# A change to a kernel

A Trainium2 kernel in raw Bass. Each change is traced through the code before it is run; then its result is given, and at the end why.

## The inputs

From the reference program:

~~~python
kernel_name = 'mk_prb_d1_jaxref_r4_49d362'
~~~

The reference program's inputs, by name, type and shape:

~~~text
L0_attn_x: float32 [4, 512, 512]
L0_attn_Win: float32 [2048, 512]
L0_attn_Wconv: float32 [1024, 1, 4]
L0_attn_bconv: float32 [1024]
L0_attn_Wx: float32 [160, 1024]
L0_attn_Wdt: float32 [1024, 128]
L0_attn_bdt: float32 [1024]
L0_attn_Wout: float32 [512, 1024]
L0_attn_A_log: float32 [1024, 16]
L0_attn_D: float32 [1024]
L0_ffn_w_gating: float32 [2, 512, 2048]
L0_ffn_w_linear: float32 [2048, 512]
~~~

## The kernel

This version passes the check below. Parts that the changes do not touch are left out, as marked.

~~~python
from contextlib import ExitStack
import concourse.bass as bass
from concourse import mybir
F32 = mybir.dt.float32
F32R = mybir.dt.float32r
BF16 = mybir.dt.bfloat16
FP8 = mybir.dt.float8e4
U8 = mybir.dt.uint8
ALU = mybir.AluOpType
ACT = mybir.ActivationFunctionType
P = 128
B, L, H = 4, 512, 512
DI, N, TAPS, R = 1024, 16, 4, 128
HID = 2048
T = B * L
HT = H // P
LT = L // P
KU = DI // P
# ... lines 19 to 21 left out
C_TAP, C_BCONV, C_BDT, C_D, NCOL = 0, 4, 5, 6, 7
CHUNK = 2048
CHUNKS = (2 * H // P * HID + HID // P * H) // CHUNK
CHUNKS_PER_B = CHUNKS // B
NS = 2
G = N // NS
G_AHEAD = G - 2
G_PER_B = G_AHEAD // (B - 1)
SLOTS = 4
# ... lines 31 to 50 stand in the diff
OUT_A_ADDED = {(5, 4): 0, (5, 15): 1, (6, 4): 2, (7, 4): 3}
LIN_COPIED = {(5, 15): 0, (6, 12): 1, (6, 15): 2, (7, 13): 3}
GELU_USED = (4, 4, 4, 4, 4)
BACK = 4
def build(nc, x, xT, win_hs, win_gate, wdt, wx, cols, alog, wffn, wout, outT):
    dram = [nc.dram_tensor(name, shape, dt, kind="Internal").ap() for name, shape, dt in (
        ("xnT_d", [B, P, HT * L], F32), ("xn8_d", [B, P, HT * L], U8), ("unit_d", [B * KU, P, 3 * L], F32),
        ("bc_d", [B, 2 * N, L], F32), ("w8_d", [CHUNKS, P, CHUNK], U8))]
    with ExitStack() as both:
        ident = both.enter_context(nc.sbuf_tensor("ident", [P, P], F32))
        neg_a = both.enter_context(nc.sbuf_tensor("neg_a", [P, KU, N], F32))
# ... lines 62 to 76 stand in the diff
        def ps(name, shape):
            return ctx.enter_context(nc.psum_tensor(name, shape, F32))
        def sem(name):
            return ctx.enter_context(nc.semaphore(name))
        x_rest = c_head
        stats = sb("stats", [P, LT, 6])
        moments = sb("moments", [P, LT, 2])
        vare, sd, rstd, newton = (sb(n, [P, LT]) for n in ("vare", "sd", "rstd", "newton"))
# ... lines 85 to 104 left out
        bc = sb("bc", [2 * N, L])
# ... lines 106 to 110 left out
        tp = [ps(f"tp{i}", [P, L]) for i in range(2)]
# ... lines 112 to 121 left out
        tp_ready, xnT_ready, xnT_stored = sem("tp_ready"), sem("xnT_ready"), sem("xnT_stored")
# ... lines 123 to 129 left out
        hsd_ready, hsd_stored = sem("hsd_ready"), [sem(f"hsd_stored{i}") for i in range(2)]
        ssm_copied, bc_stored = sem("ssm_copied"), sem("bc_stored")
        dt_mm, z_ready, exp_done, soft_ready = sem("dt_mm"), sem("z_ready"), sem("exp_done"), sem("soft_ready")
# ... lines 133 to 138 stand in the diff
            return tensor[bass.ds(n, 1), :, :].rearrange("o p n -> p (o n)")
        def run_batches(eng, body):
            with eng.Fori(0, B - 1) as b:
                body(b, False)
            body(B - 1, True)
        @block.sync
        def _(sp):
            def wait(semaphore, value):
                sp.wait_ge(semaphore, value)
                sp.sem_inc(waited, 1)
# ... lines 149 to 170 left out
            def body(b, last):
                def chunk(i):
                    c = b * CHUNKS_PER_B + i
                    wait(w8_ready, c + 1)
# ... lines 175 to 177 left out
                if last:
                    for i in range(2):
                        wait(hsd_stored[i], 16 * (B - 1) * (KU // 2) + 16)
                        wait(dt_du_stored[i], 16 * (B - 1) * (KU // DTS) + 16)
                    wait(win_split, KU)
                    wait(xn_used, B)
                wait(xnT_ready, b * HT + HT + 2)
                sp.dma_start(row(xnT_d, b), xnT[:, :, :].rearrange("p k l -> p (k l)")).then_inc(xnT_stored, 16)
                sp.dma_start(row(xn8_d, b), xn8[:, :, :].rearrange("p k l -> p (k l)")).then_inc(xn8_stored, 16)
                for k in range(KU):
                    if k % 3 == 0:
                        chunk(k // 3)
                    wait(hsd_ready, b * KU + k + 2)
                    sp.dma_start(row(unit_d, b * KU + k)[:, 2 * L:3 * L], hsd[:, k % 2, :]).then_inc(hsd_stored[k % 2], 16)
                    if last and k < G_AHEAD:
                        sp.dma_start(c_head[:, k * NS:(k + 1) * NS, :].rearrange("p n l -> p (n l)"),
                                     bc_d[0:1, N + k * NS:N + (k + 1) * NS, :].rearrange("o n l -> o (n l)").broadcast_to([P, NS * L])
                                     ).then_inc(c_loaded[k], 16)
                    elif last:
                        u = k - G_AHEAD
                        sp.dma_start(unit[:, u, :, :].rearrange("p w l -> p (w l)"), row(unit_d, u)).then_inc(unit_loaded[u], 16)
                wait(ssm_copied, b + 1)
                sp.dma_start(row(bc_d, b), bc[:, :]).then_inc(bc_stored, 16)
                if not last:
                    wait(bc_stored, 32)
                    first, states = b * (G_PER_B * NS), G_PER_B * NS
                    sp.dma_start(b_head[:, bass.ds(first, states), :].rearrange("p n l -> p (n l)"),
                                 bc_d[0:1, bass.ds(first, states), :].rearrange("o n l -> o (n l)").broadcast_to([P, states * L])
                                 ).then_inc(b_head_loaded, 16)
                for k in range(KU):
                    wait(du_ready, b * KU + k + 1 + KU)
# ... lines 209 to 211 left out
            for stored in (xnT_stored, xn8_stored, bc_stored):
                wait(stored, 16 * B + 16)
            wait(w8_stored, 16 * CHUNKS + 16)
            for stored in hsd_stored:
                wait(stored, 16 * B * (KU // 2) + 16)
            for stored in dt_du_stored:
                wait(stored, 16 * B * (KU // DTS) + 16)
        @block.gpsimd
        def _(pool):
            nc.gpsimd.memset(ident[:, :], 0.0).then_inc(ident_zero, 1)
# ... lines 222 to 230 left out
            def body(b, last):
# ... lines 232 to 235 left out
                for k in range(KU):
                    pool.wait_ge(dt_ready, b * KU + k + 1 + KU)
                    nc.gpsimd.tensor_tensor(dt_du[:, k % DTS, 1, :], dt_du[:, k % DTS, 0, :], hs[:, k, :], ALU.mult).then_inc(du_ready, 1)
            run_batches(pool, body)
        @block.vector
        def _(dve):
            LN_LINKS, CONV_LINKS = 7, TAPS - 2
            links = [0]
            def link(ins):
                links[0] += 1
                ins.then_inc(dve_done, 1)
                dve.wait_ge(dve_done, links[0])
            def statistics(x_tile):
                for t in range(LT):
                    ins = nc.vector.bn_stats(out=stats[:, t, :], in_=x_tile(t))
                link(ins)
                dve.sem_inc(waited, 1)
                for t in range(LT):
                    ins = nc.vector.bn_aggr(out=moments[:, t, :], in_=stats[:, t, :])
                link(ins)
                nc.vector.tensor_scalar(vare[:, :], moments[:, :, 1], EPS, None, ALU.add).then_inc(var_ready, 1)
            def normalise(b, x_tile):
# ... lines 258 to 263 left out
                for t in range(LT):
                    ins = nc.vector.tensor_scalar(xn[:, t, :], x_tile(t), moments[:, t, 0:1], rstd[:, t:t + 1],
                                                  ALU.subtract, ALU.mult)
                ins.then_inc(xn_ready, 1)
            def low_tiles(b, first, last):
                for h in range(first, last):
                    dve.wait_ge(xnT_ready, b * HT + h + 1 + 2)
                    nc.vector.tensor_tensor(xnT_lo[:, h, :], xnT[:, h, :], xnT_hi[:, h, :], ALU.subtract).then_inc(lo_ready, 1)
            dve.sem_inc(dt_ready, KU)
# ... lines 273 to 281 left out
            def convolve(b, k):
                dve.wait_ge(tap_ready, b * KU + k + 1)
                for back in range(1, TAPS):
                    ins = nc.vector.scalar_tensor_tensor(
# ... lines 286 to 290 left out
                ins.then_inc(conv_ready, 1)
            convolve(0, 0)
            dve.wait_ge(neg_a_ready, 1)
            nc.vector.tensor_scalar(neg_a[:, :, :], neg_a[:, :, :], -1.0, None, ALU.mult).then_inc(neg_a_ready, 1)
            dve.wait_ge(x_rest_loaded, 16 * (B - 1))
            def body(b, last):
# ... lines 297 to 299 left out
                for k in range(KU):
# ... lines 301 to 307 left out
                    if k in (1, 4, 7):
# ... lines 309 to 311 left out
                        dve.sem_inc(waited, 1)
# ... lines 313 to 316 left out
                def capped(k):
# ... lines 318 to 320 left out
                    nc.vector.tensor_scalar(soft[:, k % 3, :], z_bank[k % 3][:, :], cols_sb[:, k, C_BDT:C_BDT + 1], Z_CAP,
                                            ALU.add, ALU.min).then_inc(z_ready, 1)
# ... lines 323 to 326 left out
                for k in range(KU):
                    dve.wait_ge(soft_ready, b * KU + k + 1)
                    dve.wait_ge(dt_du_stored[k % DTS], b * (16 * KU // DTS) + 16 * (k // DTS) + 16)
                    nc.vector.scalar_tensor_tensor(
                        out=dt_du[:, k % DTS, 0, :], in0=z_bank[k % 3][:, :], scalar=cols_sb[:, k, C_BDT:C_BDT + 1],
                        in1=soft[:, k % 3, :], op0=ALU.add, op1=ALU.max).then_inc(dt_ready, 1)
# ... lines 333 to 338 left out
        def _(act):
            def copy_tiles(b, first, last):
                for h in range(first, last):
# ... lines 342 to 347 left out
                    nc.scalar.activation(xnT[:, h, :], tp[h % 2][:, :], ACT.Copy).then_inc(xnT_ready, 1)
# ... lines 349 to 351 left out
            act.sem_inc(xnT_ready, 2)
            act.sem_inc(ssm_summed, 2)
            act.sem_inc(du_ready, KU)
            act.sem_inc(hsd_ready, 1)
# ... lines 356 to 358 left out
            nc.scalar.activation(wx_hi[:, :, :], wx_sb, ACT.Copy).then_inc(wx_hi_ready, 1)
            def newest_tap(b, k):
# ... lines 361 to 363 left out
                nc.scalar.activation(conv[:, k % 2, :], proj[k % 3][:, :], ACT.Identity,
                                     bias=cols_sb[:, k, C_BCONV:C_BCONV + 1],
                                     scale=cols_sb[:, k, C_TAP + TAPS - 1:C_TAP + TAPS]).then_inc(tap_ready, 1)
            newest_tap(0, 0)
            act.wait_ge(alog_loaded, 16)
            nc.scalar.activation(neg_a[:, :, :], neg_a[:, :, :], ACT.Exp).then_inc(neg_a_ready, 1)
            def body(b, last):
# ... lines 371 to 376 left out
                def high_part(k):
                    act.wait_ge(hs_ready, b * KU + k + 1)
                    act.wait_ge(ssm_summed, b * KU + k + 1)
                    nc.scalar.activation(hs_hi[:, k % 2, :], hs[:, k, :], ACT.Copy).then_inc(hs_hi_ready, 1)
                def skip_term(k):
                    act.wait_ge(hs_ready, b * KU + k + 1)
                    act.wait_ge(hsd_stored[k % 2], b * (16 * KU // 2) + 16 * (k // 2) + 16)
                    nc.scalar.activation(hsd[:, k % 2, :], hs[:, k, :], ACT.Copy,
                                         scale=cols_sb[:, k, C_D:C_D + 1]).then_inc(hsd_ready, 1)
# ... lines 386 to 402 left out
                nc.scalar.activation(dtin[:, :], dt_ps[:, :], ACT.Copy)
                nc.scalar.activation(bc[:, :], bc_ps[0:2 * N, :], ACT.Copy).then_inc(ssm_copied, 1)
                nc.scalar.preload_act_table_set("natural_log_exp_and_others")
                if not last:
                    copy_tiles(b + 1, HT - 1, HT)
                skip_term(KU - 1)
                for k in range(KU):
                    act.wait_ge(z_ready, b * KU + k + 1)
                    nc.scalar.activation(soft[:, k % 3, :], soft[:, k % 3, :], ACT.Exp).then_inc(exp_done, 1)
                    act.wait_ge(exp_done, b * KU + k + 1)
# ... lines 413 to 418 stand in the diff
            def transposes(b, first, last):
                for h in range(first, last):
                    if h == 0:
                        pe.wait_ge(xn_ready, b + 1)
                    pe.wait_ge(xnT_ready, b * HT + h + 1)
                    for t in range(LT):
                        ins = nc.tensor.transpose(tp[h % 2][:, t * P:(t + 1) * P], xn[:, t, h * P:(h + 1) * P], ident[:, :])
                    ins.then_inc(tp_ready, 1)
            def products(bank, hi, lo, high, low, start, stop):
                nc.tensor.matmul(bank, hi, low, start=start, stop=False)
                nc.tensor.matmul(bank, lo, high, start=False, stop=False)
                return nc.tensor.matmul(bank, hi, high, start=False, stop=stop)
            def project(b, k):
                if k >= 3:
                    pe.wait_ge(conv_ready, b * KU + k - 2)
                if k == 0:
                    pe.wait_ge(xnT_ready, b * HT + HT + 2)
                    pe.wait_ge(lo_ready, b * HT + HT)
                pe.wait_ge(win_split, k + 1)
                for h in range(HT):
                    part = slice(h * P, (h + 1) * P)
                    ins = products(proj[k % 3][:, :], win_hi[:, k, part], win_lo[:, k, part], xnT_hi[:, h, :], xnT_lo[:, h, :],
                                   h == 0, h == HT - 1)
                    if k == 0 and h == 0:
                        ins.then_inc(xn_used, 1)
# ... lines 444 to 449 stand in the diff
            project(0, 1)
            pe.wait_ge(const_loaded, 32)
            pe.wait_ge(wx_split, 1)
            pe.wait_ge(wdt_loaded, 16)
            def body(b, last):
                def ssm_inputs(k):
# ... lines 456 to 460 left out
                    products(bc_ps[0:2 * N, :], wx_hi[:, k, R:], wx_lo[:, k, R:], high, low, k == 0, k == KU - 1
# ... lines 462 to 467 left out
                for k in range(2, KU):
                    project(b, k)
# ... lines 470 to 475 stand in the diff
                if not last:
                    transposes(b + 1, 2, 3)
                ssm_inputs(KU - 1)
                if not last:
                    transposes(b + 1, 3, 4)
                pe.wait_ge(ssm_copied, b + 1)
                for k in range(KU):
# ... lines 483 to 488 stand in the diff
    def group(first, name, h=0):
        for c in range(4):
            pieces[max(first + c, 0)].append((name, h, c))
    if k < FFN_UNITS:
        for i in range(2 * HIDS[k]):
            pieces[FFN[k] + i].append(("ffn", i, 0))
    if k < HT:
        group(OUT_B[k], "out_b", k)
# ... lines 497 to 502 stand in the diff
    order = []
    for k in range(KU):
        for pieces in pe_pieces(k):
            order += [(k, name, h) for name, h, c in pieces if c == 0]
    plan = {}
    for n, group in enumerate(order):
        twice = [(g, True, i) for i, g in enumerate(order)] + [(g, False, i) for i, g in enumerate(order[:n])]
        plan[group] = (n % BANKS, [(g, wrapped) for g, wrapped, i in reversed(twice) if i % BANKS == n % BANKS][:3])
# ... lines 511 to 517 stand in the diff
            return ctx.enter_context(nc.sbuf_tensor(name, shape, dt))
        def ps(name, shape):
            return ctx.enter_context(nc.psum_tensor(name, shape, F32))
        def sem(name):
            return ctx.enter_context(nc.semaphore(name))
        b_all = [b_head[:, g * NS:(g + 1) * NS, :] for g in range(G_AHEAD)]
        b_all += [sb(f"b_all{g}", [P, NS, L])[:, :, :] for g in range(G_AHEAD, G)]
        c_all = [c_head[:, g * NS:(g + 1) * NS, :] for g in range(G_AHEAD)]
        c_all += [sb(f"c_all{g}", [P, NS, L])[:, :, :] for g in range(G_AHEAD, G)]
# ... lines 527 to 535 left out
        dbu = sb("dbu", [P, DBUS, L])
        prod = sb("prod", [P, PRODS, L])
        hp = sb("hp", [P, HPS, L])
        gate_bf = sb("gate_bf", [P, MOST, L], BF16)
        up_bf = sb("up_bf", [P, MOST, L], BF16)
        act8 = sb("act8", [P, HID // P, L], U8)
        ffn_bf = sb("ffn_bf", [P, HT, L], BF16)
# ... lines 543 to 548 stand in the diff
        last_banks = [mm[0], mm[1], da[0], da[1]]
        wout_loaded, wlin_loaded = sem("wout_loaded"), sem("wlin_loaded")
        b_loaded = [sem(f"b_loaded{g}") for g in range(G)]
# ... lines 552 to 554 left out
        acc_loaded = [sem(f"acc_loaded{h}") for h in range(HT)]
        out_stored = [sem(f"out_stored{h}") for h in range(HT)]
        da_ready, dbu_ready, scanned = sem("da_ready"), sem("dbu_ready"), sem("scanned")
# ... lines 558 to 563 stand in the diff
        act_bf_ready, act8_ready = sem("act_bf_ready"), sem("act8_ready")
        lin_mm, lin_copied = sem("lin_mm"), sem("lin_copied")
        out_a_mm, out_a_added = sem("out_a_mm"), sem("out_a_added")
        out_b_mm, out_b_added = sem("out_b_mm"), sem("out_b_added")
        waited = sem("waited_b")
        block = ctx.enter_context(nc.Block())
        def ffn_groups(b, k):
            return b * (2 * HID // P) + 2 * sum(HIDS[:k])
        def wffn_loads(b, k):
            return b * (16 * sum(HIDS[k % 2::2])) + 16 * sum(HIDS[k % 2:k + 1:2])
        def bank_read(b, k, name, at):
            if name == "ffn":
                return ffn_copied, ffn_groups(b, k) + at + 1
            if name == "gate":
# ... lines 578 to 588 stand in the diff
            for k in range(HT):
                body(0, k, True)
            with eng.Fori(0, B - 1) as b:
# ... lines 592 to 595 left out
            for k in range(HT, KU):
                body(B - 1, k, False)
        def row(tensor, n):
            return tensor[bass.ds(n, 1), :, :].rearrange("o p n -> p (o n)")
        @block.sync
        def _(sp):
            def wait(semaphore, value):
                sp.wait_ge(semaphore, value)
                sp.sem_inc(waited, 1)
            def load_unit(u, slot):
                sp.dma_start(unit[:, slot, :, :].rearrange("p w l -> p (w l)"), row(unit_d, u)).then_inc(unit_loaded[slot], 16)
            def load_wgate(k):
                sp.dma_start(wgate[:, k % 2, :], win_gate[k]).then_inc(wgate_loaded[k % 2], 16)
            def load_states(b, g, all_, first, loaded):
                src = bc_d[bass.ds(b, 1), first + g * NS:first + (g + 1) * NS, :].rearrange("o n l -> o (n l)")
                sp.dma_start(all_[g][:, :, :].rearrange("p n l -> p (n l)"),
                             src.broadcast_to([P, NS * L])).then_inc(loaded[g], 16)
            def load_wffn(k):
                for j in range(HIDS[k]):
                    tile = sum(HIDS[:k]) + j
                    at = (k % 2 * MOST + j) * (CHUNK // 2)
# ... lines 617 to 625 left out
            def load_acc(b, h):
                sp.dma_start(acc[:, h, :], xT[h * P:(h + 1) * P, bass.ds(b * L, L)]).then_inc(acc_loaded[h], 16)
            def store_out(b, h):
                wait(out_b_added, b * HT + h + 1 + HT)
                sp.dma_start(outT[h * P:(h + 1) * P, bass.ds(b * L, L)], acc[:, h, :]).then_inc(out_stored[h], 16)
# ... lines 631 to 634 left out
            for g in range(G_AHEAD, G):
                load_states(0, g, b_all, 0, b_loaded)
                load_states(0, g, c_all, N, c_loaded)
# ... lines 638 to 641 left out
                load_acc(0, h)
            def loads(b, k, opening):
                u = b * KU + k
# ... lines 645 to 652 stand in the diff
                if k < FFN_UNITS - 1 and not (opening and k == 0):
                    wait(ffn_mm, ffn_groups(b, k))
                    load_wffn(k + 1)
                if k == FFN_UNITS:
                    wait(ffn_mm, ffn_groups(b, k))
                    load_wlin()
                    if not last_batch:
# ... lines 660 to 670 stand in the diff
                            load_wffn(0)
                            wait(gate_mm, u + 1)
                            load_xnT(b + 1)
            def outs(b, k):
                store_out(b - 1, k)
                wait(out_stored[k], b * 16)
# ... lines 677 to 679 left out
            with sp.Fori(0, B - 1) as b:
# ... lines 681 to 685 left out
            for k in range(HT, KU):
                loads(B - 1, k, False)
            for h in range(HT):
                store_out(B - 1, h)
            for h in range(HT):
# ... lines 691 to 699 stand in the diff
                first = opening and k == 0
                for n in range(N):
                    if n == GELU and 1 <= k <= FFN_UNITS:
                        act.wait_ge(ffn_copied, ffn_groups(b, k))
                        tiles = gate_bf[:, 0:HIDS[k - 1], :]
                        nc.scalar.activation(tiles, tiles, ACT.Gelu_apprx_tanh).then_inc(gelu_ready, 1)
                        nc.scalar.preload_act_table_set("natural_log_exp_and_others")
# ... lines 707 to 713 stand in the diff
                        nc.scalar.activation(sg[:, :], mm[plan[(before, "gate", 0)][0]][:, :], ACT.Silu).then_inc(sg_ready, 1)
# ... lines 715 to 725 stand in the diff
                        if at == 0 and not first:
                            act.wait_ge(act8_ready, b * FFN_UNITS + k)
                        act.wait_ge(ffn_mm, ffn_groups(b, k) + at + 1)
                        nc.scalar.activation((gate_bf, up_bf)[at % 2][:, at // 2, :], mm[plan[(k, "ffn", at)][0]][:, :],
                                             ACT.Copy).then_inc(ffn_copied, 1)
                    if (k, n) in LIN_COPIED:
                        h = LIN_COPIED[k, n]
                        act.wait_ge(lin_mm, b * HT + h + 1)
                        act.wait_ge(out_b_mm, b * HT + HT)
                        nc.scalar.activation(ffn_bf[:, h, :], mm[plan[(MADE["lin", h], "lin", h)][0]][:, :], ACT.Copy).then_inc(lin_copied, 1)
            run_units(act, body)
# ... lines 737 to 743 stand in the diff
                u = b * KU + k
# ... lines 745 to 779 stand in the diff
                nc.vector.tensor_tensor(y2[:, k, :], yT[k % 2][:, :], sg[:, :], ALU.mult).then_inc(y2_ready, 1)
            def add_first_half(b, h):
                dve.wait_ge(acc_loaded[h], b * 16 + 16)
                dve.wait_ge(out_a_mm, b * HT + h + 1)
                nc.vector.tensor_tensor(acc[:, h, :], mm[plan[(MADE["out_a", h], "out_a", h)][0]][:, :], acc[:, h, :],
                                        ALU.add).then_inc(out_a_added, 1)
            def add_second_half(b, h, bank):
                dve.wait_ge(out_b_mm, b * HT + h + 1 + HT)
                dve.wait_ge(out_a_added, b * HT + h + 1)
                nc.vector.tensor_tensor(acc[:, h, :], bank[:, :], acc[:, h, :], ALU.add).then_inc(out_b_added, 1)
            def body(b, k, opening):
                u = b * KU + k
# ... lines 792 to 806 stand in the diff
                    elif n == 0 and not opening:
                        times_c(b - 1, KU - 1, N - 1)
                    if k < HT and n == OUT_B_ADDED[k] and not opening:
                        add_second_half(b - 1, k, mm[plan[(k, "out_b", k)][0]])
                    if 1 <= k <= FFN_UNITS and n == GELU_USED[k - 1]:
                        tiles = gate_bf[:, 0:HIDS[k - 1], :]
                        dve.wait_ge(gelu_ready, b * FFN_UNITS + k)
                        nc.vector.tensor_tensor(tiles, tiles, up_bf[:, 0:HIDS[k - 1], :], ALU.mult).then_inc(act_bf_ready, 1)
                    if 1 <= k <= FFN_UNITS and n == GELU_USED[k - 1] + 1:
                        dve.wait_ge(act_bf_ready, b * FFN_UNITS + k)
                        dve.sem_inc(waited, 1)
# ... lines 818 to 829 left out
        def _(pe):
            def back(u, k):
                pe.wait_ge(y_t_ready, u + 1)
                for t in range(LT):
                    ins = nc.tensor.transpose(yT[k % 2][:, t * P:(t + 1) * P], y_t[:, t * P:(t + 1) * P], ident[:, :])
                ins.then_inc(back_mm, 1)
            def project_out(bank, h, c, first):
                return nc.tensor.matmul(bank[:, :], wout_sb[:, c, h * P:(h + 1) * P], y2[:, c, :],
                                        start=(c == first), stop=(c == KU // 2 - 1))
            def add_ffn(bank, b, h):
                pe.wait_ge(ident_bf_ready, 1)
                pe.wait_ge(lin_copied, b * HT + h + 1)
                return nc.tensor.matmul(bank[:, :], ident_bf[:, :], ffn_bf[:, h, :], start=False, stop=True)
            def take_bank(b, k, group, opening):
                bank, befores = plan[(k,) + group]
                for i, ((kb, name, at), wrapped) in enumerate(befores):
                    if not (opening and (wrapped or name == "out_b")) and not (i and name == "out_b"):
                        pe.wait_ge(*bank_read(b - 1 if wrapped else b, kb, name, at))
# ... lines 848 to 857 stand in the diff
                    if h == 0:
                        pe.wait_ge(wffn_loaded[k % 2], wffn_loads(b, k))
                        if k == 0:
                            pe.wait_ge(xn8_loaded, b * 16 + 16)
                    bank = take_bank(b, k, (name, h), opening)
                    pe.sem_inc(waited, 1)
                    for f in range(HT):
                        ins = nc.tensor.matmul(bank[:, :], wffn[:, k % 2, j, f, s, :].bitcast(FP8), xn8[:, f, :].bitcast(FP8),
                                               start=(f == 0), stop=(f == HT - 1))
                    ins.then_inc(ffn_mm, 1)
# ... lines 868 to 870 left out
                bank = group_bank[name]
                if name == "gate":
                    if c == 0:
                        pe.wait_ge(wgate_loaded[k % 2], unit_loads(b, k))
                        if k == 0:
                            pe.wait_ge(xnT_loaded, b * 16 + 16)
                    ins = nc.tensor.matmul(bank[:, :], wgate[:, k % 2, c * P:(c + 1) * P], xnT[:, c, :],
                                           start=(c == 0), stop=(c == 3))
                    done = gate_mm
                elif name == "lin":
                    if c == 0:
                        pe.wait_ge(wlin_loaded, b * 16 + 16)
                        pe.wait_ge(act8_ready, b * FFN_UNITS + FFN_UNITS)
                        pe.sem_inc(waited, 1)
                    for i in range(4 * c, 4 * c + 4):
                        ins = nc.tensor.matmul(bank[:, :], wlin[:, i, h * P:(h + 1) * P].bitcast(FP8), act8[:, i, :].bitcast(FP8),
                                               start=(i == 0), stop=(i == HID // P - 1))
                    done = lin_mm
                elif name == "out_a":
# ... lines 890 to 892 left out
                    ins = project_out(bank, h, c, 0)
                    done = out_a_mm
                else:
                    if c == 0:
                        pe.wait_ge(y2_ready, b * KU)
                    ins = project_out(bank, h, KU // 2 + c, KU // 2)
                    if c == 3:
                        ins = add_ffn(bank, b - 1, h)
                    done = out_b_mm
                if c == 3:
                    ins.then_inc(done, 1)
            def add_state(k, product, last):
                for t in range(LT):
                    ins = nc.tensor.matmul(yT[k % 2][:, t * P:(t + 1) * P], product[:, t * P:(t + 1) * P], ident[:, :],
                                           start=False, stop=last, is_transpose=True, skip_group_check=True)
                return ins
            def body(b, k, opening):
                u = b * KU + k
                first = opening and k == 0
                before, *after = pe_pieces(k)
                for piece in before:
                    beside(b, k, piece, opening)
# ... lines 915 to 938 stand in the diff
            def begin(h):
                for c in range(KU // 2, KU - 1):
                    project_out(last_banks[h], h, c, KU // 2)
            pe.wait_ge(y2_ready, B * KU - 1)
            pe.wait_ge(lin_copied, B * HT)
            pe.wait_ge(sg_ready, B * KU)
            pe.wait_ge(out_a_added, B * HT)
# ... lines 946 to 952 stand in the diff
            for h in range(HT):
                project_out(last_banks[h], h, KU - 1, KU // 2)
                add_ffn(last_banks[h], B - 1, h).then_inc(out_b_mm, 1)
def kernel(L0_attn_x, L0_attn_Win, L0_attn_Wconv, L0_attn_bconv, L0_attn_Wx, L0_attn_Wdt, L0_attn_bdt,
# ... lines 957 to 975 left out
    given = {
# ... lines 977 to 986 left out
~~~

## The check

Each version is built for the chip and then run in the instruction-level simulator with its race detector on. The run must end, and the outputs must be finite and agree with the reference within bounds. A version can fail by a data race, a semaphore race, a deadlock, NaN or inf, wrong values, a read of memory that it has not written, or a refusal by the build. The simulator fills memory that was never written with NaN and refuses most reads of bytes that still belong to an earlier tile.

## Change 1, to the kernel above

~~~diff
--- before.py
+++ after.py
@@ -31,20 +31,41 @@
 WINS = 4
 DTS = 4
 SWITCH, GATED, GELU = 6, 7, 2
-DBUS = 8
-POOLED = (0, 2, 5, 7, 10, 12)
-POOL_LAG, PE_LAG = 3, 4
-HPS = 6
-Y, M = len(POOLED), N - len(POOLED)
-OWN = tuple(n for n in range(N) if n not in POOLED)
-PRODS = 5
-ADDED = {n: [m for m in POOLED if min(m + PE_LAG, N - 1) == n] for n in range(N)}
+DBUS, PRODS, HPS, DECAYS, SCALED = 5, 4, 6, 2, 2
+POOL_LAG, PE_LAG, Z_AHEAD = 3, 4, 2
+LIGHT, HEAVY = (0, 2, 3, 5, 7, 8, 10, 12), (0, 1, 3, 4, 6, 7, 9, 10, 12)
+POOLED = (LIGHT, HEAVY, HEAVY, HEAVY, HEAVY, HEAVY, LIGHT, LIGHT)
+FEW, MANY = (5, 9, 13), (4, 6, 9, 11, 14)
+BY_SCALE = (MANY, FEW, FEW, FEW, FEW, (5, 8, 11, 14), MANY, MANY)
+def others(states):
+    return tuple(tuple(n for n in range(N) if n not in states[k]) for k in range(KU))
+class Ring:
+    def __init__(self, states, size):
+        self.states, self.size = states, size
+        self.order = [(k, n) for k in range(KU) for n in states[k]]
+        self.total = len(self.order)
+    def slot(self, k, n):
+        return self.order.index((k, n)) % self.size
+    def count(self, b, k, n):
+        return b * self.total + self.order.index((k, n)) + 1
+    def until(self, b, k, n=0):
+        return b * self.total + sum(at < (k, n) for at in self.order)
+    def before(self, k, n):
+        i = self.order.index((k, n))
+        if i >= self.size:
+            return self.order[i - self.size], False
+        return [at for at in self.order if self.slot(*at) == self.slot(k, n)][-1], True
+OWN, BY_POOL = others(POOLED), others(BY_SCALE)
+PROD, HP, DBU, SCALE = Ring(OWN, PRODS), Ring(POOLED, HPS), Ring(BY_POOL, DBUS), Ring(BY_SCALE, SCALED)
+DECAY = Ring(BY_SCALE, DECAYS)
+ADDED = [{n: [m for m in POOLED[k] if min(m + PE_LAG, N - 1) == n] for n in range(N)} for k in range(KU)]
 BANKS = 2
 HIDS = (3, 3, 3, 3, 4)
 FFN_UNITS, MOST = len(HIDS), max(HIDS)
 FFN, FFN_COPIED = (5, 5, 5, 5, 4), (10, 10, 10, 10, 8)
 OUT_B, OUT_B_ADDED = (11, -3, -3, -3), (15, 4, 4, 4)
 GATE = (12, 11, 11, 11, 12, 12, 12, 10)
+U_T_COPIED = 1
 OUT_A_LIN = {4: (), 5: (("out_a", 0, -3), ("lin", 0, 8), ("out_a", 1, 10)),
              6: (("out_a", 2, -3), ("lin", 1, 5), ("lin", 2, 9)), 7: (("out_a", 3, -3), ("lin", 3, 6))}
 MADE = {group[:2]: k for k in OUT_A_LIN for group in OUT_A_LIN[k]}
@@ -62,15 +83,16 @@
         b_head = both.enter_context(nc.sbuf_tensor("b_head", [P, G_AHEAD * NS, L], F32))
         c_head = both.enter_context(nc.sbuf_tensor("c_head", [P, G_AHEAD * NS, L], F32))
         unit = both.enter_context(nc.sbuf_tensor("unit", [P, 2, 3, L], F32))
+        bT_all = both.enter_context(nc.sbuf_tensor("bT_all", [P, B, LT, N], F32))
         b_head_loaded = both.enter_context(nc.semaphore("b_head_loaded"))
         c_loaded = [both.enter_context(nc.semaphore(f"c_loaded{g}")) for g in range(G)]
         unit_loaded = [both.enter_context(nc.semaphore(f"unit_loaded{i}")) for i in range(2)]
-        ahead = b_head, c_head, unit, b_head_loaded, c_loaded, unit_loaded
+        ahead = b_head, c_head, unit, bT_all, b_head_loaded, c_loaded, unit_loaded
         block_a(nc, x, win_hs, wx, wdt, cols, alog, wffn, ident, neg_a, ahead, dram)
         block_b(nc, xT, win_gate, wout, outT, ident, neg_a, ahead, dram)
 def block_a(nc, x, win_hs, wx, wdt, cols, alog, wffn, ident, neg_a, ahead, dram):
     xnT_d, xn8_d, unit_d, bc_d, w8_d = dram
-    b_head, c_head, unit, b_head_loaded, c_loaded, unit_loaded = ahead
+    b_head, c_head, unit, bT_all, b_head_loaded, c_loaded, unit_loaded = ahead
     with ExitStack() as ctx:
         def sb(name, shape, dt=F32):
             return ctx.enter_context(nc.sbuf_tensor(name, shape, dt))
@@ -133,6 +155,7 @@
         dt_ready, du_ready = sem("dt_ready"), sem("du_ready")
         dt_du_stored = [sem(f"dt_du_stored{i}") for i in range(DTS)]
         dve_done = sem("dve_done")
+        bT_mm, bT_copied = sem("bT_mm"), sem("bT_copied")
         waited = sem("waited")
         block = ctx.enter_context(nc.Block())
         def row(tensor, n):
@@ -413,6 +436,10 @@
                     nc.scalar.activation(soft[:, k % 3, :], soft[:, k % 3, :], ACT.Ln, bias=1.0).then_inc(soft_ready, 1)
                     if k == KU - 3 and not last:
                         newest_tap(b + 1, 0)
+                act.wait_ge(bT_mm, b + 1)
+                nc.scalar.activation(bT_all[:, b:b + 1, :, :] if last else bT_all[:, bass.ds(b, 1), :, :],
+                                     tp[0][:, 0:LT * 2 * N].rearrange("p (o t n) -> p o t n", o=1, t=LT)[:, :, :, 0:N],
+                                     ACT.Copy).then_inc(bT_copied, 1)
             run_batches(act, body)
         @block.tensor
         def _(pe):
@@ -444,6 +471,7 @@
                 ins.then_inc(proj_ready, 1)
             for stored in [xnT_stored, xn8_stored, bc_stored, w8_stored] + hsd_stored + dt_du_stored:
                 pe.sem_inc(stored, 16)
+            pe.sem_inc(bT_copied, 1)
             pe.wait_ge(ident_ready, 1)
             transposes(0, 0, HT)
             project(0, 0)
@@ -470,6 +498,7 @@
                     if k >= 3:
                         ssm_inputs(k - 3)
                 if not last:
+                    pe.wait_ge(bT_copied, b + 1)
                     transposes(b + 1, 0, 2)
                 ssm_inputs(KU - 3)
                 ssm_inputs(KU - 2)
@@ -483,6 +512,13 @@
                     project_dt(k)
                     if k in (2, 5) and not last:
                         project(b + 1, k // 3)
+                if not last:
+                    pe.wait_ge(xnT_ready, b * HT + HT + HT - 1 + 2)
+                else:
+                    pe.wait_ge(bT_copied, B)
+                for t in range(LT):
+                    ins = nc.tensor.transpose(tp[0][:, t * 2 * N:(t + 1) * 2 * N], bc[:, t * P:(t + 1) * P], ident[0:2 * N, 0:2 * N])
+                ins.then_inc(bT_mm, 1)
             run_batches(pe, body)
 def pe_pieces(k):
     pieces = [[] for _ in range(1 + N)]
@@ -497,6 +533,7 @@
     else:
         for name, h, first in OUT_A_LIN[k]:
             group(first, name, h)
+    pieces[GATE[k]].append(("u_T", 0, 0))
     group(GATE[k], "gate")
     return pieces
 def bank_plan():
@@ -511,7 +548,7 @@
     return plan
 def block_b(nc, xT, win_gate, wout, outT, ident, neg_a, ahead, dram):
     xnT_d, xn8_d, unit_d, bc_d, w8_d = dram
-    b_head, c_head, unit, b_head_loaded, c_loaded, unit_loaded = ahead
+    b_head, c_head, unit, bT_all, b_head_loaded, c_loaded, unit_loaded = ahead
     plan = bank_plan()
     with ExitStack() as ctx:
         def sb(name, shape, dt=F32):
@@ -543,6 +580,10 @@
         ident_bf = sb("ident_bf", [P, P], BF16)
         acc = sb("acc", [P, HT, L])
         y_t = sb("y_t", [P, L])
+        bT = sb("bT", [P, LT, N])
+        u_T = sb("u_T", [P, L])
+        scaled = sb("scaled", [P, SCALED, L])
+        decay = sb("decay", [P, DECAYS, L])
         da = [ps(f"da{i}", [P, L]) for i in range(SLOTS)]
         yT = [ps(f"yT{i}", [P, L]) for i in range(2)]
         mm = [ps(f"mm{i}", [P, L]) for i in range(BANKS)]
@@ -558,6 +599,8 @@
         prod_ready, prod_used = sem("prod_ready"), sem("prod_used")
         hp_ready, hp_used = sem("hp_ready"), sem("hp_used")
         ident_bf_ready = sem("ident_bf_ready")
+        bT_ready, u_T_mm, u_T_ready = sem("bT_ready"), sem("u_T_mm"), sem("u_T_ready")
+        scaled_ready, dbu_mm = sem("scaled_ready"), sem("dbu_mm")
         y_t_ready, back_mm, y2_ready = sem("y_t_ready"), sem("back_mm"), sem("y2_ready")
         gate_mm, sg_ready = sem("gate_mm"), sem("sg_ready")
         ffn_mm, ffn_copied, gelu_ready = sem("ffn_mm"), sem("ffn_copied"), sem("gelu_ready")
@@ -578,11 +621,19 @@
                 return sg_ready, b * KU + k + 1
             if name == "out_b":
                 return out_b_added, b * HT + k + 1
+            if name == "u_T":
+                return u_T_ready, b * KU + k + 2
             return {"lin": lin_copied, "out_a": out_a_added}[name], b * HT + at + 1
-        def state_left(u, n):
-            if n in POOLED:
-                return scanned, u * N + n + 1
-            return prod_ready, u * M + OWN.index(n) + 1
+        def state_left(b, k, n):
+            if n in POOLED[k]:
+                return scanned, (b * KU + k) * N + n + 1
+            return prod_ready, PROD.count(b, k, n)
+        def slot_left(ring, done, b, k, n):
+            (k, n), wrapped = ring.before(k, n)
+            return done, ring.count(b, k, n) + (0 if wrapped else ring.total)
+        def scanned_before(ring, b, k, n):
+            (k, n), wrapped = ring.before(k, n)
+            return scanned, (b * KU + k - (KU if wrapped else 0)) * N + n + 1
         def unit_loads(b, k):
             return b * (16 * KU // 2) + 16 * (k // 2) + 16
         def run_units(eng, body):
@@ -645,8 +696,8 @@
                 last_batch = isinstance(b, int) and not opening
                 if not (opening and k == 0) and not (last_batch and k == KU - 1):
                     wait(da_ready, u * N)
-                    wait(dbu_ready, u * N)
-                    wait(prod_used, u * M - M + 1 + PRODS)
+                    wait(dbu_ready, DBU.until(b, k))
+                    wait(prod_used, PROD.until(b, k) - len(OWN[k - 1]) + 1 + PROD.total)
                     load_unit(u + 1, (k + 1) % 2)
                     wait(gate_mm, u)
                     load_wgate((k + 1) % KU)
@@ -660,11 +711,10 @@
                         load_xn8(b + 1)
                 if k == KU - 1 and not last_batch:
                     for g in range(G):
-                        wait(dbu_ready, u * N + (g + 1) * NS)
+                        wait(dbu_ready, DBU.until(b, k, (g + 1) * NS))
                         load_states(b + 1, g, b_all, 0, b_loaded)
-                        own = sum(n < (g + 1) * NS for n in OWN)
-                        wait(prod_ready, u * M + own)
-                        wait(hp_ready, u * Y + (g + 1) * NS - own)
+                        wait(prod_ready, PROD.until(b, k, (g + 1) * NS))
+                        wait(hp_ready, HP.until(b, k, (g + 1) * NS))
                         load_states(b + 1, g, c_all, N, c_loaded)
                         if g == 5:
                             wait(lin_mm, b * HT + HT)
@@ -691,9 +741,18 @@
                 wait(out_stored[h], 16 * B)
         @block.scalar
         def _(act):
-            def sum_of(u, k):
-                act.wait_ge(hp_used, u * Y + Y + HPS)
+            def sum_of(b, k):
+                act.wait_ge(hp_used, HP.until(b, k + 1) + HP.total)
                 nc.scalar.activation(y_t[:, :], yT[k % 2][:, :], ACT.Copy).then_inc(y_t_ready, 1)
+            def scale_u(b, k, n, opening):
+                act.wait_ge(u_T_ready, b * KU + k + 1)
+                act.wait_ge(bT_ready, b + 1)
+                if not (opening and SCALE.before(k, n)[1]):
+                    act.wait_ge(*slot_left(SCALE, dbu_mm, b - 1, k, n))
+                for t in range(LT):
+                    ins = nc.scalar.activation(scaled[:, SCALE.slot(k, n), t * P:(t + 1) * P], u_T[:, t * P:(t + 1) * P], ACT.Copy,
+                                               scale=bT[:, t, n:n + 1])
+                ins.then_inc(scaled_ready, 1)
             def body(b, k, opening):
                 u = b * KU + k
                 before = (k - 1) % KU
@@ -707,7 +766,10 @@
                     if n == SWITCH and first:
                         nc.scalar.activation(ident_bf[:, :], ident[:, :], ACT.Copy).then_inc(ident_bf_ready, 1)
                     if n == SWITCH and not first:
-                        sum_of(u - 1, before)
+                        if k == 0:
+                            sum_of(b - 1, before)
+                        else:
+                            sum_of(b, before)
                         act.wait_ge(gate_mm, u)
                         if not (opening and k == 1):
                             act.wait_ge(y2_ready, u - 1)
@@ -715,11 +777,28 @@
                         nc.scalar.preload_act_table_set("natural_log_exp_and_others")
                     if n == 0:
                         act.wait_ge(unit_loaded[k % 2], unit_loads(b, k))
-                    if n >= SLOTS:
-                        act.wait_ge(*state_left(u, n - SLOTS))
-                    elif not first:
-                        act.wait_ge(*state_left(u - 1, n - SLOTS + N))
-                    nc.scalar.activation(da[n % SLOTS][:, :], unit[:, k % 2, 0, :], ACT.Exp,
+                    if n == U_T_COPIED:
+                        act.wait_ge(u_T_mm, u + 1)
+                        nc.scalar.activation(u_T[:, :], (yT[1] if first else mm[plan[(before, "u_T", 0)][0]])[:, :],
+                                             ACT.Copy).then_inc(u_T_ready, 1)
+                        if k == 0:
+                            nc.scalar.activation(bT[:, :, :].rearrange("p (o t) n -> p o t n", o=1),
+                                                 bT_all[:, 0:1, :, :] if opening else bT_all[:, bass.ds(b, 1), :, :],
+                                                 ACT.Copy).then_inc(bT_ready, 1)
+                    if n + Z_AHEAD in BY_SCALE[k]:
+                        scale_u(b, k, n + Z_AHEAD, opening)
+                    target = da[n % SLOTS][:, :]
+                    if n in BY_SCALE[k]:
+                        target = decay[:, DECAY.slot(k, n), :]
+                        if not (opening and DECAY.before(k, n)[1]):
+                            act.wait_ge(*scanned_before(DECAY, b, k, n))
+                    elif n >= SLOTS:
+                        act.wait_ge(*state_left(b, k, n - SLOTS))
+                    elif k > 0:
+                        act.wait_ge(*state_left(b, k - 1, n - SLOTS + N))
+                    elif not opening:
+                        act.wait_ge(*state_left(b - 1, KU - 1, n - SLOTS + N))
+                    nc.scalar.activation(target, unit[:, k % 2, 0, :], ACT.Exp,
                                          scale=neg_a[:, k, n:n + 1]).then_inc(da_ready, 1)
                     if k < FFN_UNITS and 0 <= n - FFN_COPIED[k] < 2 * HIDS[k]:
                         at = n - FFN_COPIED[k]
@@ -737,7 +816,7 @@
             act.wait_ge(gate_mm, B * KU)
             act.wait_ge(y2_ready, B * KU - 1)
             nc.scalar.activation(sg[:, :], mm[plan[(KU - 1, "gate", 0)][0]][:, :], ACT.Silu).then_inc(sg_ready, 1)
-            sum_of(B * KU - 1, KU - 1)
+            sum_of(B - 1, KU - 1)
         @block.gpsimd
         def _(pool):
             def body(b, k, opening):
@@ -745,35 +824,35 @@
                 for n in range(N):
                     if n == 0:
                         pool.wait_ge(unit_loaded[k % 2], unit_loads(b, k))
-                    if k == 0 and n % NS == 0:
-                        if n >= G_AHEAD * NS:
-                            pool.wait_ge(b_loaded[n // NS], b * 16 + 16)
-                        elif not opening:
-                            pool.wait_ge(b_loaded[n // NS], b * 16)
-                        elif n == 0:
-                            pool.wait_ge(b_head_loaded, 16 * (B - 1))
-                    if not (opening and k == 0 and n < DBUS):
-                        pool.wait_ge(scanned, u * N + n - DBUS + 1)
-                    nc.gpsimd.tensor_tensor(dbu[:, n % DBUS, :], unit[:, k % 2, 1, :], b_all[n // NS][:, n % NS, :], ALU.mult).then_inc(dbu_ready, 1)
+                    if n in BY_POOL[k]:
+                        if k == 0 and (n % NS == 0 or n - 1 not in BY_POOL[k]):
+                            if n >= G_AHEAD * NS:
+                                pool.wait_ge(b_loaded[n // NS], b * 16 + 16)
+                            elif not opening:
+                                pool.wait_ge(b_loaded[n // NS], b * 16)
+                            elif n == 0:
+                                pool.wait_ge(b_head_loaded, 16 * (B - 1))
+                        if not (opening and DBU.before(k, n)[1]):
+                            pool.wait_ge(*scanned_before(DBU, b, k, n))
+                        nc.gpsimd.tensor_tensor(dbu[:, DBU.slot(k, n), :], unit[:, k % 2, 1, :], b_all[n // NS][:, n % NS, :],
+                                                ALU.mult).then_inc(dbu_ready, 1)
                     m = n - POOL_LAG
-                    if m in POOLED:
-                        i = POOLED.index(m)
+                    if m in POOLED[k]:
+                        tile = hp[:, HP.slot(k, m), :]
                         pool.wait_ge(scanned, u * N + m + 1)
-                        if k == 0 and (m % NS == 0 or m - 1 not in POOLED):
+                        if k == 0 and (m % NS == 0 or m - 1 not in POOLED[k]):
                             pool.wait_ge(c_loaded[m // NS], b * 16 + 16)
-                        nc.gpsimd.tensor_tensor(hp[:, i % HPS, :], hp[:, i % HPS, :], c_all[m // NS][:, m % NS, :], ALU.mult).then_inc(hp_ready, 1)
+                        nc.gpsimd.tensor_tensor(tile, tile, c_all[m // NS][:, m % NS, :], ALU.mult).then_inc(hp_ready, 1)
             run_units(pool, body)
         @block.vector
         def _(dve):
             def times_c(b, k, n):
-                u = b * KU + k
-                r = OWN.index(n)
-                slot = (k * M + r) % PRODS
-                dve.wait_ge(scanned, u * N + n + 1)
-                dve.wait_ge(prod_used, u * M + r + 1)
-                if k == 0 and (n % NS == 0 or n - 1 not in OWN):
+                dve.wait_ge(scanned, (b * KU + k) * N + n + 1)
+                dve.wait_ge(*slot_left(PROD, prod_used, b, k, n))
+                if k == 0 and (n % NS == 0 or n - 1 not in OWN[k]):
                     dve.wait_ge(c_loaded[n // NS], b * 16 + 16)
-                nc.vector.tensor_tensor(prod[:, slot, :], da[n % SLOTS][:, :], c_all[n // NS][:, n % NS, :], ALU.mult).then_inc(prod_ready, 1)
+                nc.vector.tensor_tensor(prod[:, PROD.slot(k, n), :], da[n % SLOTS][:, :], c_all[n // NS][:, n % NS, :],
+                                        ALU.mult).then_inc(prod_ready, 1)
             def gated(u, k):
                 dve.wait_ge(back_mm, u + 1)
                 dve.wait_ge(sg_ready, u + 1)
@@ -792,15 +871,18 @@
                 first = opening and k == 0
                 for n in range(N):
                     dve.wait_ge(da_ready, u * N + n + 1)
-                    dve.wait_ge(dbu_ready, u * N + n + 1)
                     state = da[n % SLOTS][:, :]
-                    if n in POOLED:
-                        i = POOLED.index(n)
-                        dve.wait_ge(hp_used, u * Y + i + 1)
-                        state = hp[:, i % HPS, :]
-                    nc.vector.tensor_tensor_scan(state, da[n % SLOTS][:, :], dbu[:, n % DBUS, :], 0.0,
-                                                 ALU.mult, ALU.add).then_inc(scanned, 1)
-                    if n > 0 and n - 1 in OWN:
+                    given = state, dbu[:, DBU.slot(k, n), :] if n in BY_POOL[k] else None
+                    if n in BY_POOL[k]:
+                        dve.wait_ge(dbu_ready, DBU.count(b, k, n))
+                    else:
+                        dve.wait_ge(dbu_mm, SCALE.count(b, k, n) + SCALE.total)
+                        given = decay[:, DECAY.slot(k, n), :], state
+                    if n in POOLED[k]:
+                        dve.wait_ge(*slot_left(HP, hp_used, b, k, n))
+                        state = hp[:, HP.slot(k, n), :]
+                    nc.vector.tensor_tensor_scan(state, given[0], given[1], 0.0, ALU.mult, ALU.add).then_inc(scanned, 1)
+                    if n > 0 and n - 1 in OWN[k]:
                         times_c(b, k, n - 1)
                     elif n == 0 and k > 0:
                         times_c(b, k - 1, N - 1)
@@ -848,10 +930,31 @@
                     if name != "out_b" and not (opening and wrapped):
                         break
                 return mm[bank]
+            def turn_u(bank, slot):
+                for t in range(LT):
+                    ins = nc.tensor.transpose(bank[:, t * P:(t + 1) * P], unit[:, slot, 1, t * P:(t + 1) * P], ident[:, :])
+                ins.then_inc(u_T_mm, 1)
+            def turn_scaled(b, k, n):
+                pe.wait_ge(scaled_ready, SCALE.count(b, k, n))
+                pe.wait_ge(*state_left(b, k, n - SLOTS))
+                for t in range(LT):
+                    ins = nc.tensor.transpose(da[n % SLOTS][:, t * P:(t + 1) * P], scaled[:, SCALE.slot(k, n), t * P:(t + 1) * P],
+                                              ident[:, :])
+                ins.then_inc(dbu_mm, 1)
             group_bank = {}
             def beside(b, k, piece, opening):
                 name, h, c = piece
                 if name == "out_b" and opening:
+                    return
+                if name == "u_T":
+                    if isinstance(b, int) and b == B - 1 and k == KU - 1:
+                        return
+                    bank = take_bank(b, k, (name, h), opening)
+                    if k < KU - 1:
+                        pe.wait_ge(unit_loaded[(k + 1) % 2], unit_loads(b, k + 1))
+                    else:
+                        pe.wait_ge(unit_loaded[0], unit_loads(b + 1, 0))
+                    turn_u(bank, (k + 1) % 2)
                     return
                 if name == "ffn":
                     j, s = divmod(h, 2)
@@ -915,24 +1018,29 @@
                 pe.wait_ge(unit_loaded[k % 2], unit_loads(b, k))
                 if not (opening and k < 2):
                     pe.wait_ge(y2_ready, u - 1)
+                elif k == 1:
+                    pe.wait_ge(u_T_ready, 1)
                 for t in range(LT):
                     nc.tensor.matmul(yT[k % 2][:, t * P:(t + 1) * P], unit[:, k % 2, 2, t * P:(t + 1) * P], ident[:, :],
                                      start=(t == 0), stop=False, is_transpose=True, skip_group_check=True)
                 for n, pieces in enumerate(after):
-                    if n in OWN:
-                        r = OWN.index(n)
-                        pe.wait_ge(prod_ready, u * M + r + 1)
-                        add_state(k, prod[:, (k * M + r) % PRODS, :], False).then_inc(prod_used, 1)
-                    for m in ADDED[n]:
-                        i = POOLED.index(m)
-                        pe.wait_ge(hp_ready, u * Y + i + 1)
-                        add_state(k, hp[:, i % HPS, :], i == Y - 1).then_inc(hp_used, 1)
+                    if n in OWN[k]:
+                        pe.wait_ge(prod_ready, PROD.count(b, k, n))
+                        add_state(k, prod[:, PROD.slot(k, n), :], False).then_inc(prod_used, 1)
+                    for m in ADDED[k][n]:
+                        pe.wait_ge(hp_ready, HP.count(b, k, m))
+                        add_state(k, hp[:, HP.slot(k, m), :], m == POOLED[k][-1]).then_inc(hp_used, 1)
+                    if n + SLOTS in BY_SCALE[k]:
+                        turn_scaled(b, k, n + SLOTS)
                     if n == BACK and not first:
                         back(u - 1, (k - 1) % KU)
                     for piece in pieces:
                         beside(b, k, piece, opening)
-            pe.sem_inc(prod_used, PRODS)
-            pe.sem_inc(hp_used, HPS)
+            pe.sem_inc(prod_used, PROD.total)
+            pe.sem_inc(hp_used, HP.total)
+            pe.sem_inc(dbu_mm, SCALE.total)
+            pe.wait_ge(unit_loaded[0], 16)
+            turn_u(yT[1], 0)
             pe.sem_inc(out_b_mm, HT)
             pe.sem_inc(out_b_added, HT)
             run_units(pe, body)
@@ -946,7 +1054,7 @@
             begin(0)
             begin(1)
             back(B * KU - 1, KU - 1)
-            pe.wait_ge(prod_ready, B * KU * M)
+            pe.wait_ge(prod_ready, B * PROD.total)
             begin(2)
             begin(3)
             pe.wait_ge(y2_ready, B * KU)
~~~

### Trace

1. Hunks in order, no judgement.
- Constants: DBUS 8→5, PRODS 5→4; new DECAYS=2, SCALED=2, Z_AHEAD=2; POOLED becomes per unit; BY_SCALE and `Ring` give slots and counts.
- Block A: `bT_all` [P,B,LT,N] is shared by both blocks; semaphores bT_mm, bT_copied. ACT copies tp[0] to bT_all, PE transposes bc into tp[0], with a wait before `transposes(b + 1, 0, 2)`.
- `pe_pieces`: a "u_T" group before each gate, so `plan` and the mm banks shift.
- Block B: tiles bT, u_T, scaled, decay; semaphores bT_ready, u_T_mm, u_T_ready, scaled_ready, dbu_mm. `state_left` is rewritten; `slot_left` and `scanned_before` are new.
- SP waits go to ring counts. ACT gains `scale_u`, the u_T copy and the decay target. Pool makes only BY_POOL states. DVE scans with either operand pair. PE gains `turn_u`, `turn_scaled`, and a priming of dbu_mm; the primings of prod_used and hp_used change to PROD.total and HP.total.

2. Does tp[0] in block A collide? For b=0, PE waits xnT_ready >= 0+4+3+2 = 9. Priming is 2, batch 0 gives 4, and tiles 0..2 of batch 1 give 3, so tile 2, the last in tp[0], has been read. For the last batch PE waits bT_copied >= 4, which is priming 1 plus three copies. The next transposes wait bT_copied >= b+1, covering batch b-1's copy. ACT waits bT_mm >= b+1 before it rewrites bc in the next batch. These orders hold.

3. Are bT_all and bT written before being read? Each batch writes its slice. Block B copies slice b to bT at k=0, n=1, and `scale_u` waits `bT_ready, b + 1`. The first scaled state is n=4, reached at iteration 2, after that copy. The transpose of bc reads [32,128] against `ident[0:2 * N, 0:2 * N]` into 32 columns per t, 128 in all; the shapes agree.

4. Is u_T sound? At the opening PE fills yT[1] with unit 0's slot; ACT copies it out. PE's unit 1 waits `u_T_ready, 1` before reusing yT[1]. Later units use mm banks; `bank_read` returns b*8+k+2, which is unit k+1's copy, counted from 1. The skipped u_T at batch 3, k=7 has no ACT reader after it. The unit slot is reloaded after `da_ready, u * N`, and ACT passed u_T_mm for unit u-1 before those exps. Closed.

5. Are the scan operands legal? For a Pool state the scan has da (PSUM) and dbu (SBUF); for a scaled one `given = decay[...], state`, with state still da in PSUM, since hp replaces it later. There is one PSUM tensor input each time, which the Trainium skill's PSUM page requires.

6. Is da safe when PE writes it? `turn_scaled` waits `state_left(b, k, n - SLOTS)`, all scaled n are at least 4, and the next ACT exp in that bank waits for state n to leave. DVE waits `dbu_mm, SCALE.count(b, k, n) + SCALE.total`. With priming SCALE.total this is exactly the wanted transpose.

7. Does the prod and hp reuse count agree? For prod, `slot_left` at b gives count(b)+total when not wrapped, and count(b) when wrapped. The counter starts at total, so the first means "that use done" and the second means batch b-1's use done. Right for both rings.

8. Does the scaled slot reuse agree? The line is `slot_left(SCALE, dbu_mm, b - 1, k, n)`, the same function with b-1. SCALE.total is 5+3+3+3+3+4+5+5 = 31. dbu_mm starts at 31 by `pe.sem_inc(dbu_mm, SCALE.total)`, and each turn_scaled adds one. At b=0, k=0, MANY = (4,6,9,11,14) with slots 0,1,0,1,0. For n=9 the former user is (0,4), not wrapped: the value asked is (-31+1)+31 = 1. The transpose of state 4 brings dbu_mm to 32. So a wait for 1 is met by priming alone. In general the asked value is 31 short, both wrapped and not.

9. Is the reuse ordered some other way? ACT writes scaled slot 0 for n=9 at iteration 7, before exp 7. ACT's waits up to then: exp 5 waits state_left(1), which is prod_ready for state 1; exp 4 and exp 6 go to decay, whose slots are first uses at the opening and wait for nothing. At n=6 on the first unit ACT only copies ident. So ACT knows of prod 1, hence of scan 2 at most. Scan 4, the only DVE instruction that waits for state 4's transpose, is not known to be done. Reads of scaled slot 0 by PE in `turn_scaled(b, k, 4)` happen at PE's n=0, after scan 0. Nothing from that read reaches ACT before its write.

10. Could hp_used, prod_used or gate_mm carry it? At the opening the prod and hp slots for states 0 to 2 are met by priming, and gate_mm is waited only when not first. In later units, the n=6 waits (hp_used of the previous unit, gate_mm >= u, y2_ready) all concern earlier units. So there is no path.

11. Other trips. n=11 over 6 at iteration 9: ACT has waited prod_ready(4) at exp 8, which follows scan 5, not scan 6; unordered. n=14 over 9 at iteration 12: the decay wait for 11 gives scanned of 6, exp 10 gives prod 6, which follows scan 7; state 9's transpose is unordered. In the unit with (5,8,11,14), n=11 over 5 at iteration 9: exp 7 waits state_left(3); unordered. With FEW, n=13 over 5 at iteration 11: exp 10 waits state 6, so it is ordered. The hole is real in units with four or five scaled states.

12. Is decay affected too? `scanned_before` uses the scan counter, with no priming, and subtracts a batch when wrapped. For (0,9) it waits scanned of (0,4). Right. But it stands after `scale_u` in the program, by two iterations, so it does not cover scaled.

13. Deadlock check: PE at n asks for scaled_ready of n+4, issued by ACT at iteration n+2, whose earlier exps need states at or below n-3. DVE reaches those without PE's later work. There is no cycle. SBUF grows by about 3 KiB in block B (bT_all included); the total cannot be formed from the printed lines.

14. Weighing: the ACT write into `scaled` has no ordering after PE's read of the same slot, because the wait is one ring total too low for a primed semaphore. The missing order holds on every schedule from the first unit. Values may well come out right if PE is ahead, yet the race detector should report the unordered write after read. Wrong values rank behind it. The forecast is a data race on `scaled`.

Verdict before the run: it fails with a data race (chance of passing: 8 in 100).

### Result

The version failed with a data race.

~~~text
RaceCondition: Single-core race (core 0)
WRITE(scaled) without proper synchronization with prior op READ(scaled) which is PE instruction #697, but this WRITE is only synchronized with PE instructions through #692.
Prior Instruction I-7590 :  PE Matmult wait:S[scanned]>=1 out=[dt.float32@da0_set:[[512, 128], [1, 128]]] in=[dt.float32@ident_set:[[128, 128], [1, 128]], dt.float32@scaled_set:[[1024, 128], [1, 128]]] start_tensor_calc=True stop_tensor_calc=True is_transpose=True tile_size=(128, 128) tile_position=(0, 0) 
Current Instruction I-2536 : ACT Activation wait:S[dbu_mm]>=1 out=[dt.float32@scaled_set:[[1024, 128], [1, 128]]] in=[dt.float32@u_T_set:[[512, 128], [1, 128]], 0, dt.float32@bT_set+9:[[64, 128], [1, 1]], 0] func=ActivationFunctionType.Copy 
~~~

## Trying a fix

Step 8 found it. `bT_set+9` and `S[dbu_mm]>=1` identify ACT I-2536 as `scale_u(0, 0, 9)`; `S[scanned]>=1` fits PE I-7590, #697, reading state 4's slot, while ACT is synchronized only through #692. The repair must ask for 32, hence `b` in `slot_left`.

~~~diff
--- before.py
+++ after.py
@@ -749,5 +749,5 @@
                 act.wait_ge(bT_ready, b + 1)
                 if not (opening and SCALE.before(k, n)[1]):
-                    act.wait_ge(*slot_left(SCALE, dbu_mm, b - 1, k, n))
+                    act.wait_ge(*slot_left(SCALE, dbu_mm, b, k, n))
                 for t in range(LT):
                     ins = nc.scalar.activation(scaled[:, SCALE.slot(k, n), t * P:(t + 1) * P], u_T[:, t * P:(t + 1) * P], ACT.Copy,
~~~

The wait becomes 1 + 31 = 32 for state 9, reached only when state 4's last transpose completes; a wrapped user gets the previous batch's count through the same priming. The risk is a deadlock from a wait that now binds. State 14 needs state 9's transpose at PE n=5, and state 11 needs state 6's at n=2, both before the FFN bank waits that depend on later ACT copies. A second hidden race remains possible, though the other ring counts agree. Chance of passing: 84 in 100.

The patched version deadlocked.

~~~text
DeadlockException: Deadlock detected!
simulate(): machine quiescent with 8 timeline(s) still parked — deadlock:
  Core 0: DVE waits for PE, PE waits for DVE.
  The program has branches, so an instruction said to be still to come may never run.
  Core 0: DVE is stuck at I-6032 (TensorTensor, kernel.py:863): out_a_mm (Sem214) is 1 and must be >= 2. PE I-8486 (Matmult, kernel.py:919) adds 1 on each pass of its loop, and PE is stuck in that loop at I-8659; 7 more instructions would add to it.
  Core 0: PE is stuck at I-8659 (EventSemaphore, just before kernel.py:980): out_a_added (Sem215) is 1 and must be >= 2. DVE I-5904 (TensorTensor, kernel.py:863) adds 1 on each pass of its loop, and DVE is stuck in that loop at I-6032; 7 more instructions would add to it.
[cut]
~~~

### A second try, on top of the first

The race on `scaled` is gone; a deadlock it hid now shows. DVE I-6032 needs `out_a_mm` 2, from the second `out_a` group, while PE I-8659 needs `out_a_added` 2 first. In unit 5 that group's pieces run at 10 to 13, but the gate opens at 12. Inserting `u_T` before the gate shifts the two-bank alternation: `out_a` 1, `u_T`, gate, so the gate asks for the bank of a group whose last two pieces stand behind it. Unit 0 has the same slip in later batches: `out_b` runs at 11 to 14, gate at 12. One repair is to restore the gate's former bank and put `u_T` in the other after that group ends. Leaving `u_T` out of the count and moving it to piece 15 does both.

~~~diff
--- before.py
+++ after.py
@@ -534,6 +534,6 @@
         for name, h, first in OUT_A_LIN[k]:
             group(first, name, h)
-    pieces[GATE[k]].append(("u_T", 0, 0))
     group(GATE[k], "gate")
+    pieces[N - 1].append(("u_T", 0, 0))
     return pieces
 def bank_plan():
@@ -543,7 +543,8 @@
             order += [(k, name, h) for name, h, c in pieces if c == 0]
     plan = {}
+    turn = [sum(name != "u_T" for _, name, _ in order[:n]) % BANKS for n in range(len(order))]
     for n, group in enumerate(order):
         twice = [(g, True, i) for i, g in enumerate(order)] + [(g, False, i) for i, g in enumerate(order[:n])]
-        plan[group] = (n % BANKS, [(g, wrapped) for g, wrapped, i in reversed(twice) if i % BANKS == n % BANKS][:3])
+        plan[group] = (turn[n], [(g, wrapped) for g, wrapped, i in reversed(twice) if turn[i] == turn[n]][:3])
     return plan
 def block_b(nc, xT, win_gate, wout, outT, ident, neg_a, ahead, dram):
~~~

The other groups number 52 per batch, an even count, so the banks wrap as before. Piece 15 follows PE's n=14; its bank is freed by ACT or DVE at n=15 at the latest, and neither needs PE's later work. The next group in that bank waits for ACT's copy at n=1. The new risk is that ACT's n=1 now waits for a later transpose, and left-out SP or DVE lines may order something against it; that looks less likely than a pass. Chance of passing: 76 in 100.

The patched version passed the check.

The last run confirms that the race on `scaled` and the deadlock it hid are both gone; the patched version was not run on a chip. Together the patches cure both faults and keep the change whole. `u_T` moves from piece 10, 11 or 12 to piece 15, nearer ACT's copy at n=1. Neither hunk of the second patch was tested alone.

The second try says of unit 5 "whose last two pieces stand behind it". Piece 12 holds the third `out_a` piece ahead of the gate, so only the last stands behind it; two do in unit 0. That the gate asks for its bank there through `take_bank` rests on left-out lines, and unit 0's deadlock was read from the code, not run.

## Why change 1 failed

Two rules decide the case. From the code: where a wait on a primed counter is to cover a real use, its value must include the priming. Before the change there was no `scaled` ring; DVE's scan was the reader of each `dbu` slot, and Pool waited for the unprimed `scanned` before it wrote the slot again. The detector's demand for an order between the read and the write comes from the message.

The second rule, from the code and the second run: a group may ask for a bank only after every piece of the bank's last user has been issued, because the engine that frees the bank waits for that user's last piece, and PE issues in order. Before the change the gate of unit 5 alternated onto the bank of `lin` 0, whose pieces end at 11.

A chip would be exposed to the race too: the Trainium skill's architecture page says engines run in parallel, ordered only by semaphores, and calls unsynced access to one memory a real hazard. Wrong values there were not run.

The trace in hindsight. Step 8 decided the race, and step 9 rightly found nothing else ordering state 9's write.

Step 10's "So there is no path" is too wide for later units. In units 2 to 4, state 9 takes the slot of the previous unit's state 13, and ACT's wait for `gate_mm` >= u at n=6 orders that reuse: PE issues the last gate piece after that state's `turn_scaled`. Where the slot's last user is in the same unit, as in units 0, 6 and 7 for state 9, those waits do not help.

Step 11 is false for the first unit: "state 9's transpose is unordered". ACT at n=11 waits `ffn_mm` >= 2. That is the FFN piece PE issues at its n=5 (`FFN[0] + 1 = 6`), after `turn_scaled` for state 9 at the same n. The Trainium skill's tensor page says matmuls complete in program order, so n=14 over 9 is ordered there. In units 6 and 7, which have no FFN pieces, the claim holds.

Step 13 is false where it says "There is no cycle". It followed `turn_scaled` alone and left out the bank waits, although step 1 had noted that the mm banks shift. The first try's forecast looked at FFN bank waits and missed the gate's.

To carry over. When a slot-reuse wait shares a helper with other rings, substitute the first real reuse and compare the value with the semaphore's priming: a wait that priming alone meets protects nothing unless another wait on that engine covers the read. When a group is added to a rotation of banks, list every later group's new predecessor and check that its last piece is issued before the bank is asked for.
